# A change to a kernel

A Trainium2 kernel in raw Bass. Each change is traced through the code before it is run; then its result is given, and at the end why.

## The kernel

This version passes the check below.

~~~python
from contextlib import ExitStack
import concourse.bass as bass
from concourse import mybir
F32 = mybir.dt.float32
F32R = mybir.dt.float32r
I32 = mybir.dt.int32
ALU = mybir.AluOpType
ACT = mybir.ActivationFunctionType
AX_X = mybir.AxisListType.X
P = 128
SPLIT = {0: (), 1: ((4, 5), (10, 11), (14, 15)), 2: ((4, 5), (10, 11), (14, 15))}
P_RING, B_RING = 8, 4
AHEAD, REST_AT = 3, 2
LOW, MANY = 25, 16
MID = 4
class Group:
    def __init__(self, layer, tiles, block):
        self.layer, self.tiles, self.block, self.slot = layer, tiles, block, None
def cin_tower(nc, dense_ctx, ids, tables, W_top1, b_top1, W_top2, b_top2, W_top3, cin_w, cin_b, out):
    B, DENSE = dense_ctx.shape
    F = len(tables)
    D = tables[0].shape[1]
    S_OUT = cin_w[0].shape[2]
    MAPS = cin_w[1].shape[1]
    H1, H2 = W_top1.shape[1], W_top2.shape[1]
    BANK = 512
    BT = B // P
    BB = P // 2
    NB = B // BB
    COLS = BB * D
    CH = COLS // BANK
    SHIFTS = F // 2 + 1
    SH_PER = P // F
    TILES = {0: -(-SHIFTS // SH_PER), 1: -(-F * MAPS // P), 2: -(-F * MAPS // P)}
    ROWS = {0: [F * SH_PER] * TILES[0]}
    ROWS[1] = ROWS[2] = [min(P, F * MAPS - P * t) for t in range(TILES[1])]
    assert B % P == 0 and MAPS == 64 and S_OUT == P and F % 2 == 1 and D == 16
    small = [f for f in range(F) if tables[f].shape[0] % LOW == 0 and tables[f].shape[0] <= LOW * MAPS][:MANY]
    HIGHS = P // 2
    assert len(small) % 2 == 0 and LOW * D <= BANK and HIGHS <= MAPS
    runs_of_small = [(i, f, next(n for n in range(1, F) if f + n not in small))
                     for i, f in enumerate(small) if f - 1 not in small]
    STACK = TILES[1] - 1
    pairs = [(t, t + 1) for t in range(0, STACK - 1, 2)]
    GROUPS = {0: [tuple(range(t, min(t + 2, TILES[0]))) for t in range(0, TILES[0], 2)]}
    GROUPS[1] = GROUPS[2] = pairs[:MID] + [(STACK - 1, STACK)] + pairs[MID:]
    assert ROWS[1][STACK] == MAPS and STACK % 2 == 1
    def kind(l, t):
        if l and t == STACK:
            return "stack"
        return "split" if any(t in g for g in SPLIT[l]) else "whole"
    def is_split(g):
        return kind(g.layer, g.tiles[0]) == "split"
    def is_cut(g):
        return any(kind(g.layer, t) != "whole" for t in g.tiles)
    def layer(l, block):
        return [Group(l, g, block) for g in GROUPS[l]]
    def half(b):
        two = layer(2, b)
        return two[:REST_AT] + layer(0, b + 1)[AHEAD:] + two[REST_AT:] + with_next(b + 1)
    def with_next(b):
        one, zero = layer(1, b), layer(0, b + 1)
        return one[:-1] + zero[:1] + one[-1:] + zero[1:AHEAD]
    def n_tiles(groups):
        return sum(len(g.tiles) for g in groups)
    def n_cuts(groups):
        return sum(map(is_cut, groups))
    def apart(groups):
        return [Group(groups[0].layer, (t,), groups[0].block) for t in groups[0].tiles] + groups[1:]
    prologue = apart(layer(0, 0)) + apart(with_next(0))
    body = half(0) + half(1)
    tail = [g for g in half(0) if (g.layer, g.block) != (0, 2)] + layer(2, 1)
    HALF = len(half(0))
    assert 2 * HALF % P_RING == 0 and P_RING % 2 == 0
    for groups, ahead in ((prologue, len(body) - len(prologue)), (body, 0), (tail, 0)):
        for n, g in enumerate(groups):
            g.slot = 2 * (n + ahead) % P_RING
    class Run:
        def __init__(self, groups, body_no=None):
            self.groups, self.prologue, self.body_no = groups, body_no is None, body_no
            self.g0 = self.t0 = self.c0 = self.b0 = 0
            if body_no is not None:
                self.g0 = len(prologue) + body_no * len(body)
                self.t0 = n_tiles(prologue) + body_no * n_tiles(body)
                self.c0 = n_cuts(prologue) + body_no * n_cuts(body)
                self.b0 = body_no * 2
        def find(self, l, block):
            return [n for n, g in enumerate(self.groups) if (g.layer, g.block) == (l, block)]
        def block(self, n):
            return self.b0 + self.groups[n].block
        def products(self, n):
            return self.g0 + n + 1
        def tiles(self, n, k=0):
            if n < 0:
                return self.t0 - n_tiles(body[len(body) + n + 1:]) - (len(body[n].tiles) - 1 - k)
            return self.t0 + n_tiles(self.groups[:n]) + k + 1
        def cuts(self, n):
            return self.c0 + (n_cuts(self.groups[:n + 1]) if n >= 0 else -n_cuts(body[len(body) + n + 1:]))
        def back(self, n, fits):
            for m in range(n - 1, -1 if self.prologue else -len(pairs) - 1, -1):
                g = self.groups[m] if m >= 0 else body[m]
                for k in reversed(range(len(g.tiles))):
                    if fits(g, k):
                        return m, k
            return None
        def same(self, m):
            return self.groups[m] if m >= 0 else body[m]
    w_at, n_of = {}, {"whole": 0, "split": 0, "stack": 0}
    for l in range(3):
        for t in range(TILES[l]):
            w_at[l, t] = n_of[kind(l, t)]
            n_of[kind(l, t)] += 1
    def tiles_of(what):
        return [(l, t) for l in range(3) for t in range(TILES[l]) if kind(l, t) == what]
    with ExitStack() as ctx:
        def sb(name, shape, dt=F32):
            return ctx.enter_context(nc.sbuf_tensor(name, shape, dt))
        def psum(name, shape):
            return ctx.enter_context(nc.psum_tensor(name, shape, F32))
        def sem(name):
            return ctx.enter_context(nc.semaphore(name))
        x0rep = sb("x0rep", [P, TILES[1], COLS])
        staged = x0rep[:].rearrange("p t c -> p (t c)")
        w_whole = sb("w_whole", [P, n_of["whole"], S_OUT])
        w_high = sb("w_high", [P, n_of["split"], S_OUT], F32R)
        w_low = sb("w_low", [P, n_of["split"], S_OUT], F32R)
        w_stack = sb("w_stack", [P, n_of["stack"], S_OUT], F32R)
        w_stack_low = sb("w_stack_low", [MAPS, n_of["stack"], S_OUT], F32R)
        prod = sb("prod", [P, P_RING, COLS])
        high = sb("high", [P, 2, COLS], F32R)
        low = sb("low", [P, 2, COLS], F32R)
        stack = low[:, 0, :]
        xk = {1: sb("xk1", [P, COLS]), 2: sb("xk2", [P, COLS])}
        x0a = sb("x0a", [P, COLS])
        x0b = sb("x0b", [P, B_RING, COLS])
        direct01 = sb("direct01", [P, COLS])
        emb = sb("emb", [P, F, D])
        turned = sb("turned", [P, 2 * D * BB])
        x0t = turned[0:F, :].rearrange("p (i d b) -> p i d b", i=2, d=D)
        dense_t = turned[MAPS:MAPS + DENSE, 0:B]
        wt_dense = turned[MAPS:MAPS + DENSE, B:B + H1]
        ids_sb = sb("ids_sb", [P, BT, F], I32)
        ident = sb("ident", [P, P])
        sums = sb("sums", [P, 2, B])
        dense_sb = sb("dense_sb", [P, BT, DENSE])
        wt3 = sb("wt3", [P, H2 // P])
        bias = sb("bias", [P, 3 + H1 // P + H2 // P])
        MAIN = B - BB
        y_sb = emb[0:1].rearrange("p f d -> p (f d)")[:, 0:B]
        wt2 = x0a[:].rearrange("p (c m) -> p c m", m=H2)
        mlp = x0b[:].rearrange("p r c -> p (r c)")
        h1 = mlp[:, 0:H1 // P * MAIN].rearrange("p (m n) -> p m n", n=MAIN)
        h2 = mlp[:, H1 // P * MAIN:(H1 + H2) // P * MAIN].rearrange("p (m n) -> p m n", n=MAIN)
        wt1 = mlp[:, B_RING * COLS - 2 * H1:].rearrange("p (c m) -> p c m", m=H1)
        assert H1 // P * H2 == COLS and (H1 + H2) // P * MAIN + 2 * H1 <= B_RING * COLS
        N_S = len(small)
        ring, at = prod[:].rearrange("p r c -> p (r c)"), 0
        small_tables = ring[:, 0:N_S // 2 * LOW * D].rearrange("p (q c) -> p q c", c=LOW * D)
        at = N_S // 2 * LOW * D
        reached = ring[:, at:at + N_S * (HIGHS + 1)].rearrange("p (f j) -> p f j", j=HIGHS + 1)
        at += N_S * (HIGHS + 1)
        is_high = ring[:, at:at + N_S * HIGHS].rearrange("p (f j) -> p f j", j=HIGHS)
        at += N_S * HIGHS
        is_low = ring[:, at:at + N_S * LOW].rearrange("p (f j) -> p f j", j=LOW)
        at += N_S * LOW
        small_ids, highs, lows = (ring[:, at + i * N_S:at + (i + 1) * N_S] for i in range(3))
        assert at + 3 * N_S <= P_RING * COLS and N_S // 2 * P <= 2 * BANK
        shifted = x0b[:].rearrange("p r c -> p (r c)")
        high_t = shifted[:, 0:N_S // 2 * P].rearrange("p (q b) -> p q b", b=P)
        picked = shifted[:, 2 * BANK:2 * BANK + 2 * LOW * D].rearrange("p (i l d) -> p i l d", i=2, d=D)
        steps = x0a[:, 0:HIGHS + 1]
        lows_all = x0a[:, HIGHS + 1:HIGHS + 1 + LOW]
        z = [psum(f"z{l}", [P, COLS]) for l in range(3)]
        spare = [psum(f"spare{i}", [P, BANK]) for i in range(2)]
        w0_cols = nc.dram_tensor("w0_cols", (F, 2 * F, S_OUT), F32, kind="Internal").ap()
        w0_rows = nc.dram_tensor("w0_rows", (2 * F, F, S_OUT), F32, kind="Internal").ap()
        x0_dram = nc.dram_tensor("x0_dram", (NB, 2 * F, COLS), F32, kind="Internal").ap()
        s_ids = sem("ids_loaded")
        s_dense = sem("dense_loaded")
        s_wdram = sem("w0_copied")
        s_wraw = sem("cin_weights_loaded")
        s_zero = sem("staging_zeroed")
        s_mlpw = sem("mlp_weights_loaded")
        s_bias = sem("biases_loaded")
        s_ident = sem("identity_made")
        s_iota = sem("row_number_steps_made")
        s_tables = sem("small_tables_loaded")
        s_ids_cast = sem("small_ids_cast")
        s_numbers = sem("row_numbers_cut")
        s_high_turned = sem("high_indicators_transposed")
        s_high_copied = sem("high_indicators_copied")
        s_candidates = sem("candidates_made")
        s_picked = sem("candidates_masked")
        s_found = sem("small_rows_found")
        s_wsum = sem("pair_weights_added")
        s_wcopy = sem("whole_weights_copied")
        s_whigh = sem("high_weights_made")
        s_wlow = sem("low_weights_made")
        s_gather = sem("rows_gathered")
        s_turned = sem("transposes_done")
        s_x0t = sem("x0t_copied")
        s_dram = sem("x0_written")
        s_x0a = sem("x0a_loaded")
        s_x0b = [sem(f"x0b{i}_loaded") for i in range(B_RING)]
        s_x0rep = [sem(f"x0rep{t}_loaded") for t in range(TILES[1])]
        s_prod = sem("products_done")
        s_high = sem("highs_done")
        s_low = sem("lows_done")
        s_tile = sem("tiles_contracted")
        s_xk = {1: sem("xk1_ready"), 2: sem("xk2_ready")}
        s_read = [sem(f"z{l}_evacuated") for l in range(3)]
        s_sum01 = sem("direct01_summed")
        s_sum2 = sem("direct2_summed")
        s_dense_turned = sem("dense_transposed")
        s_dense_copied = sem("dense_copied")
        s_mlp_mm = sem("mlp_matmuls_done")
        s_mlp_act = sem("mlp_activated")
        s_out = sem("out_written")
        def block_rows(b):
            if isinstance(b, int):
                return x0_dram[b]
            return x0_dram[bass.ds(b, 1), :, :].rearrange("o r c -> (o r) c")
        def look_bank(i):
            return z[i % 4 // 2][:, i % 2 * BANK:i % 2 * BANK + LOW * D]
        def first_turns():
            banks = iter([spare[0], spare[1], z[1][:, 0:BANK], z[1][:, BANK:2 * BANK]])
            for i in range(2):
                for d in range(0, D, BANK // BB):
                    yield i, slice(d, d + BANK // BB), next(banks)
        RAW = {1: 0, 2: TILES[1] * S_OUT, 0: 2 * TILES[1] * S_OUT}
        RAW_T = RAW[0] + TILES[0] * S_OUT
        def raw(l, t, rows):
            return staged[0:rows, RAW[l] + t * S_OUT:RAW[l] + (t + 1) * S_OUT]
        N_WHOLE, N_HIGH, N_LOW = n_of["whole"], n_of["split"] + 2 * n_of["stack"], n_of["split"] + n_of["stack"]
        blk = ctx.enter_context(nc.Block())
        @blk.sync
        def _(sp):
            sp.dma_start(ids_sb[:], ids.rearrange("(t p) f -> p t f", p=P)).then_inc(s_ids, 16)
            sp.dma_start(dense_sb[:], dense_ctx.rearrange("(t p) f -> p t f", p=P)).then_inc(s_dense, 16)
            for i, f in enumerate(small):
                rows = tables[f].shape[0] // LOW
                sp.dma_start(small_tables[i % 2 * HIGHS:i % 2 * HIGHS + rows, i // 2, :],
                             tables[f].rearrange("(h l) d -> h (l d)", l=LOW)).then_inc(s_tables, 16)
            full = F * MAPS // P
            for l in (1, 2):
                flat = cin_w[l].rearrange("h k s -> (h k) s")
                dst = staged[:, RAW[l]:RAW[l] + full * S_OUT].rearrange("p (t s) -> p t s", s=S_OUT)
                sp.dma_start(dst, flat[0:full * P, :].rearrange("(t p) s -> p t s", p=P)).then_inc(s_wraw, 16)
                sp.dma_start(raw(l, full, F * MAPS - full * P), flat[full * P:, :]).then_inc(s_wraw, 16)
            def overlapped(b, row, step):
                rows = block_rows(b)[row:row + F, :]
                return bass.AP(rows.tensor, rows.offset, [[COLS, F], [step * COLS, SH_PER], [1, COLS]])
            def load_x0a(b):
                sp.dma_start(x0a[0:F * SH_PER, :], overlapped(b, F, 0)).then_inc(s_x0a, 16)
            def load_x0b(b, t):
                sp.dma_start(x0b[0:F * SH_PER, t % B_RING, :], overlapped(b, SH_PER * t, 1)
                             ).then_inc(s_x0b[t % B_RING], 16)
            def load_x0rep(b, t):
                for j in range(ROWS[1][t] // MAPS):
                    h = 2 * t + j or F
                    row = block_rows(b)[h:h + 1, :]
                    sp.dma_start(x0rep[j * MAPS:(j + 1) * MAPS, t, :],
                                 row.broadcast_to((MAPS, COLS))).then_inc(s_x0rep[t], 16)
            def heads(b):
                load_x0a(b)
                for t in range(B_RING):
                    load_x0b(b, t)
            def rest_of_x0b(b, run, block):
                for n in run.find(0, block):
                    tiles = [t + B_RING for t in run.groups[n].tiles if t + B_RING < TILES[0]]
                    if tiles:
                        sp.wait_ge(s_prod, run.products(n))
                    for t in tiles:
                        load_x0b(b, t)
            def write_block(bt, i, rounds):
                sp.wait_ge(s_x0t, rounds)
                for twice in (1, 0):
                    sp.dma_start(block_rows(bt * 2 + i)[twice * F:(twice + 1) * F, :],
                                 x0t[:, i].rearrange("p d b -> p (d b)")).then_inc(s_dram, 16)
            def write_x0(bt, rounds):
                for i in range(2):
                    write_block(bt, i, rounds)
            write_block(0, 0, 2)
            sp.wait_ge(s_dram, 2 * 16)
            heads(0)
            write_block(0, 1, 4)
            rest_of_x0b(0, Run(prologue), 0)
            sp.wait_ge(s_wcopy, N_WHOLE)
            sp.wait_ge(s_whigh, N_HIGH)
            sp.wait_ge(s_wlow, N_LOW)
            for g in GROUPS[1]:
                for t in g:
                    load_x0rep(0, t)
            sp.wait_ge(s_prod, Run(prologue).products(Run(prologue).find(0, 0)[-1]))
            sp.wait_ge(s_dram, 4 * 16)
            heads(1)
            rest_of_x0b(1, Run(prologue), 1)
            def one_half(run, i, turned):
                b = run.b0 + i
                for n, g in zip(run.find(2, i), GROUPS[2]):
                    sp.wait_ge(s_prod, run.products(n))
                    for t in g:
                        load_x0rep(b + 1, t)
                if turned is not None:
                    write_x0(turned, (turned + 1) * (D // 4))
                    sp.wait_ge(s_dram, (turned + 1) * 64)
            with nc.Fori(0, BT - 1, engines=[mybir.EngineType.SP], hint_back_edge=True) as bt:
                run = Run(body, bt)
                one_half(run, 0, bt + 1)
                heads(bt * 2 + 2)
                rest_of_x0b(bt * 2 + 2, run, 2)
                one_half(run, 1, None)
                heads(bt * 2 + 3)
                rest_of_x0b(bt * 2 + 3, run, 3)
            run = Run(tail, BT - 1)
            one_half(run, 0, None)
            sp.wait_ge(s_prod, run.products(run.find(0, 1)[-1]))
            direct = P - MAPS
            sp.dma_start(wt1[0:direct, 0, :], W_top1[direct:2 * direct, :]).then_inc(s_mlpw, 16)
            sp.dma_start(wt1[direct:P, 0, :], W_top1[0:direct, :]).then_inc(s_mlpw, 16)
            sp.dma_start(wt1[:, 1, :], W_top1[P:2 * P, :]).then_inc(s_mlpw, 16)
            sp.dma_start(wt2[:], W_top2.rearrange("(c p) m -> p c m", p=P)).then_inc(s_mlpw, 16)
            sp.wait_ge(s_mlp_act, 2 * (H1 // P + H2 // P + 1))
            sp.dma_start(out.rearrange("b o -> o b"), y_sb[:]).then_inc(s_out, 16)
            sp.wait_ge(s_out, 16)
        @blk.gpsimd
        def _(pool):
            pool.memset(ident[:], 0.0).then_inc(s_ident, 1)
            pool.wait_ge(s_ident, 1)
            pool.affine_select(out=ident[:], in_=ident[:], compare_op=ALU.not_equal, fill=1.0,
                               base=0, pattern=[[-1, P]], channel_multiplier=1).then_inc(s_ident, 1)
            pool.iota(steps, [[LOW, HIGHS + 1]], base=0, channel_multiplier=0, allow_small_or_imprecise_dtypes=True).then_inc(s_iota, 1)
            pool.iota(lows_all, [[1, LOW]], base=0, channel_multiplier=0, allow_small_or_imprecise_dtypes=True).then_inc(s_iota, 1)
            pool.wait_ge(s_ids, 16)
            def gather(t, column):
                for f in range(F):
                    if t == 0 and f in small:
                        continue
                    pool.indirect_dma_start(
                        emb[:, f, :], None, tables[f],
                        bass.IndirectOffsetOnAxis(ap=column(f), axis=0)).then_inc(s_gather, 16)
            for t in range(BT):
                if t:
                    pool.wait_ge(s_turned, t * D // 4)
                gather(t, lambda f: ids_sb[:, t, f:f + 1])
        @blk.scalar
        def _(act):
            act.dma_start(w0_cols[:, 0:F, :], cin_w[0]).then_inc(s_wdram, 16)
            act.dma_start(w0_cols[:, F:, :], cin_w[0]).then_inc(s_wdram, 16)
            act.dma_start(w0_rows[0:F], cin_w[0]).then_inc(s_wdram, 16)
            act.dma_start(w0_rows[F:], cin_w[0]).then_inc(s_wdram, 16)
            act.wait_ge(s_high_turned, 1)
            for i in range(2):
                part = slice(i * BANK // P, min((i + 1) * BANK // P, N_S // 2))
                act.activation(high_t[:, part, :], spare[i][:, 0:(part.stop - part.start) * P].rearrange(
                    "p (q b) -> p q b", b=P), ACT.Copy).then_inc(s_high_copied, 1)
            act.wait_ge(s_wdram, 4 * 16)
            act.wait_ge(s_zero, 1)
            def load_w0(t, js, at, src, per_h, per_k):
                apart = js if len(js) < SH_PER else [None]
                for j in apart:
                    rows, lo, n = (slice(0, F * SH_PER), 0, SH_PER) if j is None else (
                        slice(j, F * SH_PER, SH_PER), j, 1)
                    act.dma_start(staged[rows, at + t * S_OUT:at + (t + 1) * S_OUT],
                                  bass.AP(src.tensor, (SH_PER * t + lo) * per_k,
                                          [[per_h + per_k, F], [per_k, n], [1, S_OUT]])).then_inc(s_wraw, 16)
            for t in range(TILES[0]):
                js = [j for j in range(SH_PER) if SH_PER * t + j < SHIFTS]
                load_w0(t, js, RAW[0], w0_cols, 2 * F * S_OUT, S_OUT)
                load_w0(t, [j for j in js if t or j], RAW_T, w0_rows, S_OUT, F * S_OUT)
            for l in range(3):
                act.dma_start(bias[:, l:l + 1], cin_b[l].rearrange("(p o) -> p o", o=1)).then_inc(s_bias, 16)
            for m in range(H1 // P):
                act.dma_start(bias[:, 3 + m:4 + m],
                              b_top1[m * P:(m + 1) * P].rearrange("(p o) -> p o", o=1)).then_inc(s_bias, 16)
            for m in range(H2 // P):
                act.dma_start(bias[:, 3 + H1 // P + m:4 + H1 // P + m],
                              b_top2[m * P:(m + 1) * P].rearrange("(p o) -> p o", o=1)).then_inc(s_bias, 16)
            act.dma_start(wt_dense, W_top1[2 * P:2 * P + DENSE, :]).then_inc(s_mlpw, 16)
            for c in range(H2 // P):
                act.dma_start(wt3[:, c:c + 1], W_top3[c * P:(c + 1) * P, :]).then_inc(s_mlpw, 16)
            act.wait_ge(s_wraw, 16 * N_WRAW)
            act.wait_ge(s_wsum, 1)
            for l, t in tiles_of("split"):
                r = ROWS[l][t]
                act.activation(w_high[0:r, w_at[l, t], :], raw(l, t, r), ACT.Copy).then_inc(s_whigh, 1)
            for l, t in tiles_of("stack"):
                for half_rows in (slice(0, MAPS), slice(MAPS, P)):
                    act.activation(w_stack[half_rows, w_at[l, t], :], raw(l, t, MAPS), ACT.Copy
                                   ).then_inc(s_whigh, 1)
            act.wait_ge(s_dense_turned, 1)
            act.activation(dense_t, z[2][0:DENSE, 0:B], ACT.Copy).then_inc(s_dense_copied, 1)
            def copy_x0t(r, before):
                act.wait_ge(s_turned, before + r + 1)
                act.activation(x0t[:, :, 4 * r:4 * r + 4, :].rearrange("p i d b -> p d i b"),
                               spare[r % 2][0:F, :].rearrange("p (d i b) -> p d i b", d=4, i=2),
                               ACT.Copy).then_inc(s_x0t, 1)
            for r, (i, dims, bank) in enumerate(first_turns()):
                act.wait_ge(s_turned, r + 1)
                act.activation(x0t[:, i, dims, :], bank[0:F, :].rearrange("p (d b) -> p d b", b=BB), ACT.Copy
                               ).then_inc(s_x0t, 1)
            act.wait_ge(s_bias, 16 * (3 + H1 // P + H2 // P))
            def relu(dst, l, rows):
                return act.activation(dst, z[l][rows, :], ACT.Relu, bias=bias[rows, l:l + 1])
            def evacuate(l, tiles, b):
                act.wait_ge(s_tile, tiles)
                maps, rest = slice(0, MAPS), slice(MAPS, P)
                if l < 2:
                    relu(xk[l + 1][maps, :], l, maps)
                    relu(xk[l + 1][rest, :], l, maps).then_inc(s_xk[l + 1], 1)
                    if not isinstance(b, int) or b:
                        act.wait_ge(s_sum01, b)
                    relu(direct01[rest if l == 0 else maps, :], l, rest).then_inc(s_read[l], 1)
                else:
                    relu(z[2][:], l, slice(0, P)).then_inc(s_read[l], 1)
            def groups(run, turn_at, mlp_at=None):
                def at_once(m):
                    return run.prologue and run.groups[m].layer == 0 or m + 1 == mlp_at
                for n, g in enumerate(run.groups):
                    l = g.layer
                    if n == mlp_at:
                        mlp_part(0, 0, MAIN)
                    if is_cut(g):
                        act.wait_ge(s_prod, run.products(n))
                        user = run.back(n, lambda u, k: is_cut(u) and k == len(u.tiles) - 1)
                        if user:
                            act.wait_ge(s_tile, run.tiles(*user))
                        if is_split(g):
                            act.activation(high[0:ROWS[l][g.tiles[0]]], prod[0:ROWS[l][g.tiles[0]], g.slot:g.slot + 2, :],
                                           ACT.Copy).then_inc(s_high, 1)
                        else:
                            act.activation(stack[0:MAPS, :], prod[0:MAPS, g.slot + 1, :], ACT.Copy
                                           ).then_inc(s_high, 1)
                    for m, h in enumerate(run.groups[:n + 1]):
                        lag = 0 if at_once(m) else EVACUATE_LAG[h.layer]
                        if h.tiles == GROUPS[h.layer][-1] and n == min(m + lag, len(run.groups) - 1):
                            evacuate(h.layer, run.tiles(m, len(h.tiles) - 1), run.block(m))
                    if n - COPY_LAG in turn_at:
                        r = turn_at[n - COPY_LAG]
                        before = run.body_no + 1
                        if r == 0:
                            act.wait_ge(s_dram, before * 64)
                        copy_x0t(r, before * (D // 4))
            def mlp_part(part, c0, n):
                done = part * MLP_STEPS
                for m in range(H1 // P):
                    act.wait_ge(s_mlp_mm, done + m + 1)
                    act.activation(h1[:, m, 0:n], spare[m % 2][:, 0:n], ACT.Relu,
                                   bias=bias[:, 3 + m:4 + m]).then_inc(s_mlp_act, 1)
                for m in range(H2 // P):
                    q = H1 // P + m
                    act.wait_ge(s_mlp_mm, done + q + 1)
                    act.activation(h2[:, m, 0:n], spare[q % 2][:, 0:n], ACT.Relu,
                                   bias=bias[:, 3 + q:4 + q]).then_inc(s_mlp_act, 1)
                q = MLP_STEPS - 1
                act.wait_ge(s_mlp_mm, done + q + 1)
                act.activation(y_sb[:, c0:c0 + n], spare[q % 2][0:1, 0:n], ACT.Copy).then_inc(s_mlp_act, 1)
            groups(Run(prologue), {})
            with nc.Fori(0, BT - 1, engines=[mybir.EngineType.Activation], hint_back_edge=True) as bt:
                groups(Run(body, bt), TURN_AT)
            groups(Run(tail, BT - 1), {}, mlp_at=HALF - AHEAD)
            mlp_part(1, MAIN, BB)
        @blk.vector
        def _(dve):
            dve.memset(staged[:, RAW[0]:RAW_T + TILES[0] * S_OUT], 0.0).then_inc(s_zero, 1)
            dve.memset(x0rep[MAPS:P, STACK, :], 0.0).then_inc(s_zero, 1)
            assert RAW_T + TILES[0] * S_OUT <= STACK * COLS
            dve.wait_ge(s_ids, 16)
            for i, f, n in runs_of_small:
                dve.tensor_copy(small_ids[:, i:i + n], ids_sb[:, 0, f:f + n]).then_inc(s_ids_cast, 1)
            dve.wait_ge(s_ids_cast, len(runs_of_small))
            dve.wait_ge(s_iota, 2)
            dve.tensor_tensor(reached, small_ids.unsqueeze(2).broadcast_to((P, N_S, HIGHS + 1)),
                              steps.unsqueeze(1).broadcast_to((P, N_S, HIGHS + 1)), ALU.is_ge
                              ).then_inc(s_numbers, 1)
            dve.wait_ge(s_numbers, 1)
            dve.tensor_tensor(is_high, reached[:, :, 0:HIGHS], reached[:, :, 1:HIGHS + 1], ALU.subtract
                              ).then_inc(s_numbers, 1)
            dve.tensor_reduce(highs, reached[:, :, 1:HIGHS + 1], AX_X, ALU.add).then_inc(s_numbers, 1)
            dve.wait_ge(s_numbers, 3)
            dve.tensor_scalar(lows, highs, -float(LOW), None, ALU.mult).then_inc(s_numbers, 1)
            dve.wait_ge(s_numbers, 4)
            dve.tensor_tensor(highs, lows, small_ids, ALU.add).then_inc(s_numbers, 1)
            dve.wait_ge(s_numbers, 5)
            dve.tensor_tensor(is_low, highs.unsqueeze(2).broadcast_to((P, N_S, LOW)),
                              lows_all.unsqueeze(1).broadcast_to((P, N_S, LOW)), ALU.is_equal
                              ).then_inc(s_numbers, 1)
            dve.wait_ge(s_numbers, 6)
            def pick(i):
                dve.wait_ge(s_candidates, i + 1)
                if i >= 2:
                    dve.wait_ge(s_found, i - 1)
                dve.tensor_tensor(picked[:, i % 2], look_bank(i).rearrange("p (l d) -> p l d", d=D),
                                  is_low[:, i, :].unsqueeze(2).broadcast_to((P, LOW, D)), ALU.mult
                                  ).then_inc(s_picked, 1)
            def find(i):
                dve.wait_ge(s_picked, i + 1)
                dve.tensor_reduce(emb[:, small[i], :], picked[:, i % 2].rearrange("p l d -> p d l"),
                                  AX_X, ALU.add).then_inc(s_found, 1)
            for i in range(N_S):
                pick(i)
                if i:
                    find(i - 1)
            find(N_S - 1)
            dve.wait_ge(s_wraw, 16 * N_WRAW)
            n = TILES[0] * S_OUT
            dve.tensor_tensor(staged[:, RAW[0]:RAW[0] + n], staged[:, RAW[0]:RAW[0] + n],
                              staged[:, RAW_T:RAW_T + n], ALU.add).then_inc(s_wsum, 1)
            dve.wait_ge(s_wsum, 1)
            for l, t in tiles_of("whole"):
                r = ROWS[l][t]
                dve.tensor_copy(w_whole[0:r, w_at[l, t], :], raw(l, t, r)).then_inc(s_wcopy, 1)
            dve.wait_ge(s_whigh, N_HIGH)
            for l, t in tiles_of("split"):
                r = ROWS[l][t]
                dve.tensor_tensor(w_low[0:r, w_at[l, t], :], raw(l, t, r),
                                  w_high[0:r, w_at[l, t], :].bitcast(F32), ALU.subtract).then_inc(s_wlow, 1)
            for l, t in tiles_of("stack"):
                dve.tensor_tensor(w_stack_low[:, w_at[l, t], :], raw(l, t, MAPS),
                                  w_stack[0:MAPS, w_at[l, t], :].bitcast(F32), ALU.subtract).then_inc(s_wlow, 1)
            def sum01(b):
                dve.wait_ge(s_read[1], b + 1)
                dve.wait_ge(s_read[0], b + 1)
                dve.tensor_reduce(columns(0, b), direct01[:].rearrange("p (d b) -> p b d", d=D),
                                  AX_X, ALU.add).then_inc(s_sum01, 1)
            def sum2(b):
                dve.wait_ge(s_read[2], b + 1)
                dve.tensor_reduce(columns(1, b), z[2][:].rearrange("p (d b) -> p b d", d=D),
                                  AX_X, ALU.add).then_inc(s_sum2, 1)
            def columns(part, b):
                return sums[:, part, b * BB:(b + 1) * BB] if isinstance(b, int) else sums[:, part, bass.ds(b * BB, BB)]
            def low_part(run, n):
                g = run.same(n)
                rows = ROWS[g.layer][g.tiles[0]]
                dve.wait_ge(s_high, run.cuts(n))
                if is_split(g):
                    dve.tensor_tensor(low[0:rows], prod[0:rows, g.slot:g.slot + 2, :],
                                      high[0:rows].bitcast(F32), ALU.subtract).then_inc(s_low, 1)
                else:
                    dve.tensor_tensor(stack[MAPS:P, :], prod[0:MAPS, g.slot + 1, :],
                                      stack[0:MAPS, :].bitcast(F32), ALU.subtract).then_inc(s_low, 1)
            def groups(run):
                for n, g in enumerate(run.groups):
                    l, b, size = g.layer, run.block(n), len(g.tiles)
                    rows = ROWS[l][g.tiles[0]]
                    dst = prod[0:rows, g.slot:g.slot + size, :]
                    users = [u for u in (run.back(n, lambda h, k: h.slot + k == g.slot + i)
                                         for i in range(size)) if u]
                    whole = [u for u in users if kind(run.same(u[0]).layer, run.same(u[0]).tiles[u[1]]) == "whole"]
                    if whole:
                        dve.wait_ge(s_tile, run.tiles(*max(whole)))
                    if len(users) > len(whole):
                        dve.wait_ge(s_low, run.cuts(max(u for u in users if u not in whole)[0]))
                    first = g.tiles[0] == 0
                    if l == 0:
                        if first:
                            dve.wait_ge(s_x0a, (b + 1) * 16)
                        for t in g.tiles:
                            loads = len(range(t % B_RING, TILES[0], B_RING))
                            dve.wait_ge(s_x0b[t % B_RING], (b * loads + t // B_RING + 1) * 16)
                        at = g.tiles[0] % B_RING
                        in0 = x0b[0:rows, at:at + size, :]
                        in1 = x0a[0:rows, :]
                    else:
                        if first:
                            dve.wait_ge(s_xk[l], b + 1)
                        if l == 1:
                            for t in g.tiles:
                                dve.wait_ge(s_x0rep[t], (b + 1) * 16 * (ROWS[l][t] // MAPS))
                        in0 = x0rep[:, g.tiles[0]:g.tiles[0] + size, :]
                        in1 = xk[l][:]
                    in1 = in1.unsqueeze(1).broadcast_to((rows, size, COLS))
                    dve.tensor_tensor(dst, in0, in1, ALU.mult).then_inc(s_prod, 1)
                    if (n or not run.prologue) and is_cut(run.same(n - 1)):
                        low_part(run, n - 1)
                    if not run.prologue and l == 2 and g.tiles == GROUPS[l][0]:
                        sum01(b)
                    if not run.prologue and l == 1 and g.tiles == GROUPS[l][3]:
                        sum2(b - 1)
            groups(Run(prologue))
            with nc.Fori(0, BT - 1, engines=[mybir.EngineType.DVE], hint_back_edge=True) as bt:
                groups(Run(body, bt))
            groups(Run(tail, BT - 1))
            sum2(NB - 1)
        @blk.tensor
        def _(pe):
            pe.wait_ge(s_ident, 2)
            pe.wait_ge(s_numbers, 2)
            for q in range(N_S // 2):
                per = BANK // P
                mm = pe.transpose(spare[q // per][:, q % per * P:(q % per + 1) * P],
                                  is_high[:, 2 * q:2 * q + 2, :].rearrange("p f j -> p (f j)"), ident[:])
            mm.then_inc(s_high_turned, 1)
            pe.wait_ge(s_high_copied, 2)
            pe.wait_ge(s_tables, 16 * N_S)
            for i in range(N_S):
                if i >= 4:
                    pe.wait_ge(s_picked, i - 3)
                part = slice(i % 2 * HIGHS, i % 2 * HIGHS + tables[small[i]].shape[0] // LOW)
                pe.matmul(look_bank(i), high_t[part, i // 2, :], small_tables[part, i // 2, :],
                          start=True, stop=True).then_inc(s_candidates, 1)
            pe.wait_ge(s_dense, 16)
            for t in range(BT):
                mm = pe.transpose(z[2][0:DENSE, t * P:(t + 1) * P], dense_sb[:, t, :], ident[:])
            mm.then_inc(s_dense_turned, 1)
            pe.wait_ge(s_dense_copied, 1)
            def turn(r):
                for i in range(4):
                    mm = pe.transpose(spare[r % 2][0:F, i * P:(i + 1) * P], emb[:, :, 4 * r + i], ident[:])
                mm.then_inc(s_turned, 1)
            pe.wait_ge(s_gather, 16 * (F - N_S))
            pe.wait_ge(s_found, N_S)
            for i, dims, bank in first_turns():
                rows = slice(i * BB, (i + 1) * BB)
                for j, d in enumerate(range(D)[dims]):
                    mm = pe.transpose(bank[0:F, j * BB:(j + 1) * BB], emb[rows, :, d], ident[rows, rows])
                mm.then_inc(s_turned, 1)
            pe.wait_ge(s_wcopy, N_WHOLE)
            pe.wait_ge(s_whigh, N_HIGH)
            pe.wait_ge(s_wlow, N_LOW)
            pe.wait_ge(s_x0t, D // 4)
            def contract(l, weights, data, start, stop):
                for c in range(CH):
                    cols = slice(c * BANK, (c + 1) * BANK)
                    mm = pe.matmul(z[l][:, cols], weights, data[:, cols], start=start, stop=stop)
                return mm
            def groups(run, turn_at, mlp_at=None):
                for n, g in enumerate(run.groups):
                    l, b = g.layer, run.block(n)
                    if n == mlp_at:
                        mlp_part(0, 0, MAIN)
                    if g.tiles[0] == 0:
                        if l == 2:
                            pe.wait_ge(s_xk[2], b + 1)
                        elif not isinstance(b, int) or b:
                            pe.wait_ge(s_read[l], b)
                    if n in turn_at:
                        r = turn_at[n]
                        if r == 0:
                            pe.wait_ge(s_gather, (run.body_no + 2) * (16 * F) - 16 * N_S)
                        pe.wait_ge(s_x0t, run.body_no * (D // 4) + (D // 4 + r - 1))
                    if not is_split(g):
                        pe.wait_ge(s_prod, run.products(n))
                    for k, t in enumerate(g.tiles):
                        r, w, what = ROWS[l][t], w_at[l, t], kind(l, t)
                        start = t == GROUPS[l][0][0]
                        stop = t == GROUPS[l][-1][-1]
                        if what == "whole":
                            mm = contract(l, w_whole[0:r, w, :], prod[0:r, g.slot + k, :], start, stop)
                        elif what == "stack":
                            pe.wait_ge(s_high, run.cuts(n))
                            contract(l, w_stack_low[:, w, :], stack[0:r, :], False, False)
                            pe.wait_ge(s_low, run.cuts(n))
                            mm = contract(l, w_stack[:, w, :], stack, False, False)
                        else:
                            if k == 0:
                                pe.wait_ge(s_high, run.cuts(n))
                                for j, u in enumerate(g.tiles):
                                    contract(l, w_high[0:r, w_at[l, u], :], high[0:r, j, :], False, False)
                                    contract(l, w_low[0:r, w_at[l, u], :], high[0:r, j, :], False, False)
                                pe.wait_ge(s_low, run.cuts(n))
                            mm = contract(l, w_high[0:r, w, :], low[0:r, k, :], False, False)
                        mm.then_inc(s_tile, 1)
                    if n in turn_at:
                        turn(turn_at[n])
            def mlp_part(part, c0, n):
                done = part * MLP_STEPS
                if part == 0:
                    pe.wait_ge(s_mlpw, 16 * N_MLPW)
                    pe.wait_ge(s_x0t, BT * (D // 4))
                    pe.wait_ge(s_sum2, NB - 1)
                    pe.wait_ge(s_sum01, NB - 1)
                else:
                    pe.wait_ge(s_sum01, NB)
                    pe.wait_ge(s_sum2, NB)
                def free(q):
                    if done + q >= 2:
                        pe.wait_ge(s_mlp_act, done + q - 1)
                for m in range(H1 // P):
                    free(m)
                    ms = slice(m * P, (m + 1) * P)
                    o = spare[m % 2][:, 0:n]
                    pe.matmul(o, wt_dense[:, ms], dense_t[:, c0:c0 + n], start=True, stop=False)
                    pe.matmul(o, wt1[:, 0, ms], sums[:, 0, c0:c0 + n], start=False, stop=False)
                    pe.matmul(o, wt1[:, 1, ms], sums[:, 1, c0:c0 + n], start=False, stop=True).then_inc(s_mlp_mm, 1)
                for m in range(H2 // P):
                    q = H1 // P + m
                    free(q)
                    for c in range(H1 // P):
                        pe.wait_ge(s_mlp_act, done + c + 1)
                        mm = pe.matmul(spare[q % 2][:, 0:n], wt2[:, c, m * P:(m + 1) * P], h1[:, c, 0:n],
                                       start=(c == 0), stop=(c == H1 // P - 1))
                    mm.then_inc(s_mlp_mm, 1)
                q = MLP_STEPS - 1
                free(q)
                for c in range(H2 // P):
                    pe.wait_ge(s_mlp_act, done + H1 // P + c + 1)
                    mm = pe.matmul(spare[q % 2][0:1, 0:n], wt3[:, c:c + 1], h2[:, c, 0:n],
                                   start=(c == 0), stop=(c == H2 // P - 1))
                mm.then_inc(s_mlp_mm, 1)
            groups(Run(prologue), {})
            with nc.Fori(0, BT - 1, engines=[mybir.EngineType.PE], hint_back_edge=True) as bt:
                groups(Run(body, bt), TURN_AT)
            groups(Run(tail, BT - 1), {}, mlp_at=HALF - AHEAD)
            mlp_part(1, MAIN, BB)
TURN_AT = {4 + 2 * r: r for r in range(4)}
EVACUATE_LAG = {0: 2, 1: 2, 2: 0}
COPY_LAG = 2
MLP_STEPS = 4 + 2 + 1
N_MLPW = 7
N_WRAW = 4 + 6 + 2 + 5 + 2 + 2
def kernel(**inputs):
    import numpy as _np
    import concourse.bacc as _bacc
    from concourse import mybir as _mybir
    from concourse.bass_utils import run_bass_kernel_spmd as _run
    nc = _bacc.Bacc("TRN2", target_bir_lowering=False, num_devices=1)
    arrays = {}
    def given(name):
        a = _np.ascontiguousarray(inputs[name])
        arrays[f"in_{name}_dram"] = a
        return nc.dram_tensor(f"in_{name}_dram", a.shape, _mybir.dt.from_np(a.dtype), kind="ExternalInput").ap()
    n_tables = inputs["ids"].shape[1]
    out = nc.dram_tensor("out_0_dram", (inputs["ids"].shape[0], 1), _mybir.dt.float32, kind="ExternalOutput").ap()
    cin_tower(nc, given("dense_ctx"), given("ids"), [given(f"tbl_{i}") for i in range(n_tables)],
              given("W_top1"), given("b_top1"), given("W_top2"), given("b_top2"), given("W_top3"),
              [given(f"L0_rec_w{i}") for i in range(3)], [given(f"L0_rec_b{i}") for i in range(3)], out)
    r = _run(nc, [arrays], core_ids=[0])
    return r.results[0]["out_0_dram"]
~~~

## The check

Each version is built for the chip and then run in the instruction-level simulator with its race detector on. The run must end, and the outputs must be finite and agree with the reference within bounds. A version can fail by a data race, a semaphore race, a deadlock, NaN or inf, wrong values, a read of memory that it has not written, or a refusal by the build. The simulator fills memory that was never written with NaN and refuses most reads of bytes that still belong to an earlier tile. The race detector takes semaphore waits and drains, with what follows from them, as order. Queue order serves between TensorE's matmuls and transposes, except in the row-tile case below; on another engine it does not order a compute instruction's write after an earlier compute instruction's read, whatever the distance. It also counts as data races, when nothing orders them, two engines on one PSUM bank and 32-partition quadrant, reads included; two matmuls from different row tiles of one tiling mode into one bank and quadrant; and two Pool instructions in which different Q7 cores both read or both write the same 16 partitions, the cores being counted from each operand's start partition. A wait on an engine's compute instruction covers its earlier compute instructions. Most reads of SBUF or PSUM bytes last written under another tensor's name are refused, padding included.

## Change 1, to the kernel above

~~~diff
--- before.py
+++ after.py
@@ -11,7 +11,7 @@
 SPLIT = {0: (), 1: ((4, 5), (10, 11), (14, 15)), 2: ((4, 5), (10, 11), (14, 15))}
 P_RING, B_RING = 8, 4
 AHEAD, REST_AT = 3, 2
-LOW, MANY = 25, 16
+LOW, MANY = 10, 18
 MID = 4
 class Group:
     def __init__(self, layer, tiles, block):
@@ -35,9 +35,9 @@
     ROWS = {0: [F * SH_PER] * TILES[0]}
     ROWS[1] = ROWS[2] = [min(P, F * MAPS - P * t) for t in range(TILES[1])]
     assert B % P == 0 and MAPS == 64 and S_OUT == P and F % 2 == 1 and D == 16
-    small = [f for f in range(F) if tables[f].shape[0] % LOW == 0 and tables[f].shape[0] <= LOW * MAPS][:MANY]
-    HIGHS = P // 2
-    assert len(small) % 2 == 0 and LOW * D <= BANK and HIGHS <= MAPS
+    small = [f for f in range(F) if tables[f].shape[0] % LOW == 0 and tables[f].shape[0] <= LOW * P][:MANY]
+    HIGHS = max(tables[f].shape[0] for f in small) // LOW
+    assert LOW * D <= BANK // 2
     runs_of_small = [(i, f, next(n for n in range(1, F) if f + n not in small))
                      for i, f in enumerate(small) if f - 1 not in small]
     STACK = TILES[1] - 1
@@ -155,8 +155,8 @@
         assert H1 // P * H2 == COLS and (H1 + H2) // P * MAIN + 2 * H1 <= B_RING * COLS
         N_S = len(small)
         ring, at = prod[:].rearrange("p r c -> p (r c)"), 0
-        small_tables = ring[:, 0:N_S // 2 * LOW * D].rearrange("p (q c) -> p q c", c=LOW * D)
-        at = N_S // 2 * LOW * D
+        small_tables = ring[:, 0:N_S * LOW * D].rearrange("p (f c) -> p f c", c=LOW * D)
+        at = N_S * LOW * D
         reached = ring[:, at:at + N_S * (HIGHS + 1)].rearrange("p (f j) -> p f j", j=HIGHS + 1)
         at += N_S * (HIGHS + 1)
         is_high = ring[:, at:at + N_S * HIGHS].rearrange("p (f j) -> p f j", j=HIGHS)
@@ -164,10 +164,10 @@
         is_low = ring[:, at:at + N_S * LOW].rearrange("p (f j) -> p f j", j=LOW)
         at += N_S * LOW
         small_ids, highs, lows = (ring[:, at + i * N_S:at + (i + 1) * N_S] for i in range(3))
-        assert at + 3 * N_S <= P_RING * COLS and N_S // 2 * P <= 2 * BANK
+        assert at + 3 * N_S <= P_RING * COLS and N_S * P + 2 * LOW * D <= B_RING * COLS
         shifted = x0b[:].rearrange("p r c -> p (r c)")
-        high_t = shifted[:, 0:N_S // 2 * P].rearrange("p (q b) -> p q b", b=P)
-        picked = shifted[:, 2 * BANK:2 * BANK + 2 * LOW * D].rearrange("p (i l d) -> p i l d", i=2, d=D)
+        high_t = shifted[0:HIGHS, 0:N_S * P].rearrange("p (f b) -> p f b", b=P)
+        picked = shifted[:, N_S * P:N_S * P + 2 * LOW * D].rearrange("p (i l d) -> p i l d", i=2, d=D)
         steps = x0a[:, 0:HIGHS + 1]
         lows_all = x0a[:, HIGHS + 1:HIGHS + 1 + LOW]
         z = [psum(f"z{l}", [P, COLS]) for l in range(3)]
@@ -220,8 +220,12 @@
             if isinstance(b, int):
                 return x0_dram[b]
             return x0_dram[bass.ds(b, 1), :, :].rearrange("o r c -> (o r) c")
-        def look_bank(i):
-            return z[i % 4 // 2][:, i % 2 * BANK:i % 2 * BANK + LOW * D]
+        def candidates(i):
+            at = i % 4 * (BANK // 2)
+            return z[0][:, at:at + LOW * D]
+        per_bank = [slice(i, min(i + BANK // P, N_S)) for i in range(0, N_S, BANK // P)]
+        def high_bank(i):
+            return spare[0] if i == 4 else z[1 + i // 2][:, i % 2 * BANK:(i % 2 + 1) * BANK]
         def first_turns():
             banks = iter([spare[0], spare[1], z[1][:, 0:BANK], z[1][:, BANK:2 * BANK]])
             for i in range(2):
@@ -239,7 +243,7 @@
             sp.dma_start(dense_sb[:], dense_ctx.rearrange("(t p) f -> p t f", p=P)).then_inc(s_dense, 16)
             for i, f in enumerate(small):
                 rows = tables[f].shape[0] // LOW
-                sp.dma_start(small_tables[i % 2 * HIGHS:i % 2 * HIGHS + rows, i // 2, :],
+                sp.dma_start(small_tables[0:rows, i, :],
                              tables[f].rearrange("(h l) d -> h (l d)", l=LOW)).then_inc(s_tables, 16)
             full = F * MAPS // P
             for l in (1, 2):
@@ -349,11 +353,10 @@
             act.dma_start(w0_cols[:, F:, :], cin_w[0]).then_inc(s_wdram, 16)
             act.dma_start(w0_rows[0:F], cin_w[0]).then_inc(s_wdram, 16)
             act.dma_start(w0_rows[F:], cin_w[0]).then_inc(s_wdram, 16)
-            act.wait_ge(s_high_turned, 1)
-            for i in range(2):
-                part = slice(i * BANK // P, min((i + 1) * BANK // P, N_S // 2))
-                act.activation(high_t[:, part, :], spare[i][:, 0:(part.stop - part.start) * P].rearrange(
-                    "p (q b) -> p q b", b=P), ACT.Copy).then_inc(s_high_copied, 1)
+            for i, part in enumerate(per_bank):
+                act.wait_ge(s_high_turned, i + 1)
+                act.activation(high_t[:, part, :], high_bank(i)[0:HIGHS, 0:(part.stop - part.start) * P].rearrange(
+                    "p (f b) -> p f b", b=P), ACT.Copy).then_inc(s_high_copied, 1)
             act.wait_ge(s_wdram, 4 * 16)
             act.wait_ge(s_zero, 1)
             def load_w0(t, js, at, src, per_h, per_k):
@@ -389,7 +392,7 @@
                     act.activation(w_stack[half_rows, w_at[l, t], :], raw(l, t, MAPS), ACT.Copy
                                    ).then_inc(s_whigh, 1)
             act.wait_ge(s_dense_turned, 1)
-            act.activation(dense_t, z[2][0:DENSE, 0:B], ACT.Copy).then_inc(s_dense_copied, 1)
+            act.activation(dense_t, spare[1][0:DENSE, 0:B], ACT.Copy).then_inc(s_dense_copied, 1)
             def copy_x0t(r, before):
                 act.wait_ge(s_turned, before + r + 1)
                 act.activation(x0t[:, :, 4 * r:4 * r + 4, :].rearrange("p i d b -> p d i b"),
@@ -490,7 +493,7 @@
                 dve.wait_ge(s_candidates, i + 1)
                 if i >= 2:
                     dve.wait_ge(s_found, i - 1)
-                dve.tensor_tensor(picked[:, i % 2], look_bank(i).rearrange("p (l d) -> p l d", d=D),
+                dve.tensor_tensor(picked[:, i % 2], candidates(i).rearrange("p (l d) -> p l d", d=D),
                                   is_low[:, i, :].unsqueeze(2).broadcast_to((P, LOW, D)), ALU.mult
                                   ).then_inc(s_picked, 1)
             def find(i):
@@ -586,22 +589,21 @@
         def _(pe):
             pe.wait_ge(s_ident, 2)
             pe.wait_ge(s_numbers, 2)
-            for q in range(N_S // 2):
-                per = BANK // P
-                mm = pe.transpose(spare[q // per][:, q % per * P:(q % per + 1) * P],
-                                  is_high[:, 2 * q:2 * q + 2, :].rearrange("p f j -> p (f j)"), ident[:])
-            mm.then_inc(s_high_turned, 1)
-            pe.wait_ge(s_high_copied, 2)
+            for i, part in enumerate(per_bank):
+                for j, f in enumerate(range(N_S)[part]):
+                    mm = pe.transpose(high_bank(i)[0:HIGHS, j * P:(j + 1) * P], is_high[:, f, :], ident[:])
+                mm.then_inc(s_high_turned, 1)
             pe.wait_ge(s_tables, 16 * N_S)
             for i in range(N_S):
+                pe.wait_ge(s_high_copied, i // (BANK // P) + 1)
                 if i >= 4:
                     pe.wait_ge(s_picked, i - 3)
-                part = slice(i % 2 * HIGHS, i % 2 * HIGHS + tables[small[i]].shape[0] // LOW)
-                pe.matmul(look_bank(i), high_t[part, i // 2, :], small_tables[part, i // 2, :],
+                rows = tables[small[i]].shape[0] // LOW
+                pe.matmul(candidates(i), high_t[0:rows, i, :], small_tables[0:rows, i, :],
                           start=True, stop=True).then_inc(s_candidates, 1)
             pe.wait_ge(s_dense, 16)
             for t in range(BT):
-                mm = pe.transpose(z[2][0:DENSE, t * P:(t + 1) * P], dense_sb[:, t, :], ident[:])
+                mm = pe.transpose(spare[1][0:DENSE, t * P:(t + 1) * P], dense_sb[:, t, :], ident[:])
             mm.then_inc(s_dense_turned, 1)
             pe.wait_ge(s_dense_copied, 1)
             def turn(r):
~~~

### Trace

1. The hunks, in order.
- `LOW, MANY = 10, 18`: a table row in SBUF becomes `LOW * D` = 160 columns; up to 18 tables.
- `small`, `HIGHS`, assert: admits tables of up to 1280 rows; `HIGHS` is the largest row count over 10, at most 128.
- `small_tables`: one column block per table in `prod`, all from partition 0.
- `high_t`, `picked` in `x0b`: `high_t` is `[HIGHS, N_S, 128]`, `picked` follows at `N_S * P`.
- `candidates`, `per_bank`, `high_bank`: candidates in four 256-column slots of `z[0]`; transposed indicators in `z[1]`, `z[2]`, `spare[0]`.
- Table load: destination `small_tables[0:rows, i, :]`; `s_tables`.
- ScalarE copies: one per entry of `per_bank`; `s_high_turned`, `s_high_copied`.
- Dense copy: source moves from `z[2]` to `spare[1]`.
- `pick`: reads `candidates(i)`.
- TensorE: transposes per table, a wait on `s_high_copied` inside the lookup loop, matmul into `candidates(i)`, dense transposes into `spare[1]`.

2. Sizes. `BB` = 64, `COLS` = 1024, so each `z[l]` is 1024 fp32 columns. The Trainium skill, "PSUM — Partial Sum Buffer", gives a bank as 2 KiB, 512 fp32 values: each `z[l]` is two banks, each `spare` one, eight in all. The table shapes are not printed; `N_S` is at most 18, and the case `i == 4` in `high_bank` fits 17 or 18. The trace uses 18.

3. Does SBUF scratch fit? In `prod` at the worst case `HIGHS` = 128: 18·160 = 2880, 18·129 = 2322, 18·128 = 2304, 18·10 = 180, 3·18 = 54, total 7740 of 8192 columns. In `x0b`: 18·128 + 320 = 2624 of 4096. `steps` and `lows_all` take 139 columns of `x0a`. No tensor grows, and both asserts hold; `160 <= 256` holds as well.

4. Is the lookup arithmetic intact? `steps` holds 0, 10, …, 10·`HIGHS`. `is_high[:, f, j]` is 1 where 10j ≤ id < 10(j+1). The transpose takes `is_high[:, f, :]` of `[128, HIGHS]` to `[HIGHS, 128]` in PSUM at partition 0. The matmul contracts `high_t[0:rows, i, :]` with `small_tables[0:rows, i, :]`, both from partition 0, into `[128, 160]`. Only loaded rows are read. The values are right if the ordering is right.

5. The indicator banks. `per_bank` is 0:4, 4:8, 8:12, 12:16, 16:18. `high_bank` gives `z[1]` columns 0:512, `z[1]` 512:1024, `z[2]` 0:512, `z[2]` 512:1024, `spare[0]`: five different banks. TensorE raises `s_high_turned` to i+1 on the last transpose into bank i; the Trainium skill, "TensorE: Matmul & The Clock Gate", states that matmuls complete in program order, so that covers the earlier three. ScalarE has `act.wait_ge(s_high_turned, i + 1)` before reading bank i, while TensorE has moved to another bank. No shared bank here.

6. The removed `pe.wait_ge(s_high_copied, 2)`. Its replacement is `pe.wait_ge(s_high_copied, i // (BANK // P) + 1)`: 1 for i = 0..3, 3 for i = 9, 5 for i = 17. Table i lies in part i // 4, so the read of `high_t` follows its copy. The last wait, 5, covers every ScalarE read of the indicator banks, ahead of `first_turns` rewriting `spare[0]` and `z[1]`. That reuse is ordered.

7. The candidate slots. `at = i % 4 * 256`:
- i = 0: columns 0:160, first bank of `z[0]`
- i = 1: columns 256:416, first bank
- i = 2: columns 512:672, second bank
- i = 3: columns 768:928, second bank
- i = 4: columns 0:160, first bank again

The old `look_bank` gave the four slots four banks, `z[0]` and `z[1]` both halves. Now two slots share each bank, on all 128 partitions, so on all four quadrants.

8. Is VectorE's read of slot 0 kept apart from TensorE's write of slot 1? `pick(0)` has `dve.wait_ge(s_candidates, 1)`, met when matmul 0 completes, then reads `candidates(0)`. Matmul 1 waits on `s_high_copied >= 1`, already met, and `if i >= 4: pe.wait_ge(s_picked, i - 3)` is skipped for i = 1. So matmul 1 does not wait for `pick(0)`. In the other direction, `pick(0)` waits for count 1 only, not count 2; its earlier waits on `s_numbers` are VectorE's own. Neither instruction is ordered against the other. The check counts two engines on one bank and quadrant as a data race, and the Trainium skill, "PSUM — Partial Sum Buffer", states that disjoint columns of one bank and quadrant still collide. This is an unordered pair on the first bank of `z[0]`, whatever the timing.

9. Later trips repeat it. Matmul 3 writes the second bank with no `s_picked` wait while `pick(2)`, released at `s_candidates >= 3`, reads it. Matmul 4 waits `s_picked >= 1`, which covers `pick(0)` but not `pick(1)`, reading columns 256:416 of the same bank. Matmul 9 waits `s_picked >= 6` (picks 0..5), writes slot 1, and `pick(8)` reads slot 0 unordered. Matmul 17 waits 14, writes slot 1 beside `pick(16)` on slot 0. The wait protects the columns, not the bank. With fewer tables than 18 the pair at i = 0, 1 remains.

10. Do the `start=True` flags spoil the neighbour slot? Each matmul is `start=True, stop=True`; clearing the bits leaves data in place and nothing accumulates, so values would survive in the simulator. Not a fault on its own.

11. Dense through `spare[1]`. `B` must be at most 512 columns; `dense_t` and `wt_dense` share 2048 columns, and `mlp_part` already writes `spare[m % 2][:, 0:n]` with n = `B - BB`, so `B` is a multiple of 128 with `B - 64 <= 512`, hence at most 512. The slice fits. The transposes are read after `act.wait_ge(s_dense_turned, 1)`, and `pe.wait_ge(s_dense_copied, 1)` precedes `first_turns`, which rewrites `spare[1]`. Closed by those two waits.

12. Can anything hang? ScalarE copies need TensorE transposes, which need `s_numbers >= 2` from VectorE; matmuls need copies, tables and picks three behind; picks need matmuls. No cycle forms. `s_gather` counts use `F - N_S` and follow the new `small`. `N_WRAW` is untouched. First writes to `z[0]` in the prologue come after `pe.wait_ge(s_found, N_S)`, which follows the last pick.

13. Weighing. Shapes, space and semaphore counts hold, and no build refusal appears from the printed lines, though the table shapes are unseen. The fault certain on every schedule is step 8: `pick(0)` reading `z[0]` columns 0:160 and matmul 1 writing columns 256:416 of the same bank with no wait between them. It arises in the setup phase, before any contraction. The forecast is a data race, a PSUM bank conflict between TensorE and VectorE.

Verdict before the run: it fails with a data race (chance of passing: 3 in 100).

### Result

The version failed with a data race.

~~~text
PsumBankConflict: PSUM bank conflict (core 0): DVE READ(z0) and the earlier PE WRITE(z0) both use PSUM bank 0, partitions 0-31, and nothing orders them: the earlier instruction is PE instruction #20 and engine DVE is only synchronized with PE instructions through #19.
Prior Instruction I-2345 :  PE Matmult wait:S[high_indicators_copied]>=1 out=[dt.float32@z0_set+256:[[1024, 128], [1, 160]]] in=[dt.float32@prod_set+160:[[8192, 100], [1, 160]], dt.float32@x0b_set+128:[[4096, 100], [1, 128]]] start_tensor_calc=True stop_tensor_calc=True tile_size=(128, 128) tile_position=(0, 0)  update:S[candidates_made]++1
Current Instruction I-1591 : DVE TensorTensor wait:S[candidates_made]>=1 out=[dt.float32@x0b_set+2304:[[4096, 128], [1, 160]]] in=[dt.float32@z0_set:[[1024, 128], [1, 160]], dt.float32@prod_set+7398:[[8192, 128], [1, 10], [0, 16]]] op=AluOpType.mult  update:S[candidates_masked]++1
~~~

## Trying a fix

Step 8 found this fault. PE #20 is matmul 1, writing 160 columns at `z0_set+256`; the DVE instruction is `pick(0)`, reading `z0_set` from column 0 and released at `S[candidates_made]>=1`, so it is synchronized through #19 only. Each slot in flight needs its own bank, whose indicators are already copied.

~~~diff
--- before.py
+++ after.py
@@ -222,6 +222,6 @@
             return x0_dram[bass.ds(b, 1), :, :].rearrange("o r c -> (o r) c")
         def candidates(i):
-            at = i % 4 * (BANK // 2)
-            return z[0][:, at:at + LOW * D]
+            at = i % 3 * BANK
+            return z[at // COLS][:, at % COLS:at % COLS + LOW * D]
         per_bank = [slice(i, min(i + BANK // P, N_S)) for i in range(0, N_S, BANK // P)]
         def high_bank(i):
@@ -597,6 +597,6 @@
             for i in range(N_S):
                 pe.wait_ge(s_high_copied, i // (BANK // P) + 1)
-                if i >= 4:
-                    pe.wait_ge(s_picked, i - 3)
+                if i >= 3:
+                    pe.wait_ge(s_picked, i - 2)
                 rows = tables[small[i]].shape[0] // LOW
                 pe.matmul(candidates(i), high_t[0:rows, i, :], small_tables[0:rows, i, :],
~~~

Three slots now take both banks of `z[0]` and the first of `z[1]`. Matmul i waits for pick i - 3, the last reader of its bank. The third bank held indicators 0 to 3, whose copy is covered by `s_high_copied >= 1` before matmul 2. `first_turns` reuses `z[1]` only after `s_found` reaches `N_S`. The dense bank stays separate. The remaining risk is a later fault that this early stop hid, in the unseen table shapes or the dense move. Chance of passing: 88 in 100.

The patched version passed the check.

The run confirms that one bank per slot, with a wait for pick i - 3, removes the conflict, and no second fault showed; the patched version was not run on a chip. The patch cures the fault. It gives up the fourth slot and the confinement of candidates to `z[0]`. One bank per slot is not the only cure: waiting for pick i - 1 before every matmul would also order a shared bank, with one slot in flight at a time. The two hunks were not tested separately.

## Why change 1 failed

The rule is the one that step 8 cites from the page on PSUM: two engines on one bank and quadrant collide even at disjoint columns. Before the change `look_bank` gave each of the four slots its own bank, so a wait for a slot's last pick also covered its bank. By that page a chip would be harmed when the accesses overlap: `PSUM_COLLISION`, status 1004, and mostly wrong data read (not run).

The trace in hindsight. The forecast was right: step 8 decided it, on the slot table of step 7, and named the exact pair. Two phrases are off, without effect on the verdict. Step 12 puts the picks "three behind", but in the failing version `pe.wait_ge(s_picked, i - 3)` waits for `pick(i - 4)`, four behind, as step 9 has it; no cycle forms either way. Step 5's "earlier three" is one in the last part, 16:18.

Step 2 rested on unprinted table shapes and assumed `N_S` = 18; `x0b_set+2304` = 18·128 confirms it. Matmul 1 contracts 100 rows, and `prod_set+7398`, the start of `is_low`, gives `HIGHS` = 125, since 2880 + 18·126 + 18·125 = 7398. Step 3 used a worst case of 128.

The first run settles that the build accepted the kernel. The repeats in step 9 are the same fault, not reported by that run; the patched version does not have them.

To carry over. When a change repacks PSUM slots that two engines use, map each slot to its bank (512 fp32 columns) and its 32-partition quadrants. Then check that the waits order every two accesses by different engines to one bank and quadrant, two reads included, and not only those to the same columns.
